# A change to a kernel

A Trainium2 kernel in raw Bass. Each change is traced through the code before it is run; then its result is given, and at the end why.

## The inputs

The reference program's inputs, by name, type and shape:

~~~text
L0_attn_x: float32 [1, 2048, 128]
L0_attn_Wqkv: float32 [128, 384]
L0_attn_bqkv: float32 [384]
L0_attn_Wout: float32 [128, 128]
L0_attn_bout: float32 [128]
L0_ffn_fast_b: float32 [16, 16]
L0_ffn_w_fc: float32 [512, 128]
L0_ffn_w_proj: float32 [128, 512]
L0_ffn_u: float32 [512, 16]
L0_ffn_v: float32 [16, 128]
L0_ffn_gate: float32 []
L1_attn_Wq: float32 [128, 128]
L1_attn_Wk: float32 [128, 128]
L1_attn_Wv: float32 [128, 128]
L1_attn_Wo: float32 [128, 128]
L1_ffn_wq: float32 [128, 128]
L1_ffn_wk: float32 [128, 128]
L1_ffn_wv: float32 [128, 128]
L1_ffn_wo: float32 [128, 128]
L1_ffn_w_router: float32 [128, 8]
L1_ffn_wg: float32 [8, 128, 384]
L1_ffn_wu: float32 [8, 128, 384]
L1_ffn_wd: float32 [8, 384, 128]
L1_ffn_g1: float32 [128]
L1_ffn_g2: float32 [128]
~~~

## The kernel

This version passes the check below. Parts that the changes do not touch are left out, as marked.

~~~python
from contextlib import ExitStack
import numpy as np
import concourse.bass as bass
from concourse import mybir
P = 128
S = 2048
T = S // P
H, D = 16, 8
HQ = 4
NQ = H // HQ
CH = 512
NC = S // CH
TC = CH // P
E = 8
HID = 384
HC = HID // P
F0 = 512
RANK = 16
STACK = 8 * D
KROWS = 96
Q_PARTS = (0, 1, 2, 0, 1, 2, 0, 1)
# ... lines 22 to 27 stand in the diff
AX = mybir.AxisListType
PAIR_OF_ONES = float(np.array([0x3F803F80], np.uint32).view(np.float32)[0])
FLOOR = -3.0e38
MASKED = -1.0e30
GROUPS = [(c, t) for c in range(NC) for t in range(TC * (c + 1))]
NG = len(GROUPS)
DIAG = [k for k, (c, t) in enumerate(GROUPS) if t >= TC * c]
LAST = [max(k for k, (c, t) in enumerate(GROUPS) if c == cc) for cc in range(NC)]
ALONE, PAIRED = 6, 3
RING = 4
def first_pass_order():
    order, late = [], []
    for cq in range(NC):
        for n, (g, i, kc) in enumerate((g, i, kc) for g in range(HQ) for i in range(TC) for kc in range(cq + 1)):
# ... lines 42 to 48 left out
LEAD = 60
# ... lines 50 to 54 left out
    _, cq, _, i, kc = UNITS[u]
# ... lines 56 to 59 left out
def first_pass_steps():
# ... lines 61 to 70 left out
    total = sum(unit_columns(u) for u in range(LEAD))
# ... lines 72 to 87 left out
class Chain:
    def __init__(self, eng, sem):
        self.eng, self.sem, self.n = eng, sem, 0
    def then(self, ins):
        self.n += 1
        ins.then_inc(self.sem, 1)
        self.eng.wait_ge(self.sem, self.n)
class Core:
    def __init__(self, nc, ctx):
        self.nc, self.ctx = nc, ctx
    def sb(self, name, shape, dt=F32):
        return self.ctx.enter_context(self.nc.sbuf_tensor(name, shape, dt))
    def sem(self, name):
        return self.ctx.enter_context(self.nc.semaphore(name))
    def dram(self, name, shape, dt):
        return self.nc.dram_tensor(name, shape, dt, kind="Internal").ap()
# ... lines 104 to 112 left out
def load(nc, core, tag, pairs):
    landed = core.sem(f"{tag}_landed")
    with nc.Block() as block:
        @block.sync
        def _(sp):
            for dst, src in pairs[0::2]:
                sp.dma_start(dst, src).then_inc(landed, 16)
            sp.wait_ge(landed, 16 * len(pairs))
        @block.scalar
        def _(act):
            for dst, src in pairs[1::2]:
                act.dma_start(dst, src).then_inc(landed, 16)
# ... lines 125 to 128 left out
        def _(pool):
            ch = Chain(pool, made)
            for name, word in (("qs", 0.0), ("ks", PAIR_OF_ONES)):
                ch.then(pool.memset(c[name][STACK:KROWS].rearrange("p a h t -> p (a h t)").bitcast(F32), word))
            ch.then(pool.memset(c["ident"][:], 0.0))
            ch.then(pool.memset(c["identb"][:], 0.0))
            ch.then(pool.memset(c["future"][:], 0.0))
            ch.then(pool.affine_select(out=c["ident"][:], in_=c["ident"][:], compare_op=ALU.not_equal, fill=1.0,
                                       base=0, pattern=[[-1, P]], channel_multiplier=1))
            ch.then(pool.affine_select(out=c["identb"][:], in_=c["identb"][:], compare_op=ALU.not_equal, fill=1.0,
                                       base=0, pattern=[[-1, P]], channel_multiplier=1))
            ch.then(pool.affine_select(out=c["future"][:], in_=c["future"][:], compare_op=ALU.is_ge, fill=MASKED,
                                       base=0, pattern=[[-1, P]], channel_multiplier=1))
def norm_transpose(nc, core, ps, ident, tag, src, tok, cols, rms_gain=None, eps=1e-5):
# ... lines 143 to 150 left out
    with nc.Block() as block:
        @block.vector
        def _(dve):
            ch = Chain(dve, chain)
            for t in range(T):
                last = dve.bn_stats(st[:, t, :], src[:, t, :])
            ch.then(last)
            for t in range(T):
                last = dve.bn_aggr(mv[:, t, :], st[:, t, :])
            ch.then(last)
            if rms_gain is None:
                dve.tensor_scalar(var[:], mv[:, :, 1], eps, None, ALU.add).then_inc(var_ready, 1)
            else:
                ch.then(dve.tensor_tensor(var[:], mv[:, :, 0], mv[:, :, 0], ALU.mult))
                dve.scalar_tensor_tensor(out=var[:], in0=mv[:, :, 1], scalar=eps, in1=var[:],
                                         op0=ALU.add, op1=ALU.add).then_inc(var_ready, 1)
            dve.wait_ge(root_ready, 1)
            ch.then(dve.reciprocal(rstd[:], root[:]))
            for t in range(T):
                if rms_gain is None:
                    dve.tensor_scalar(tok[:, t, :], src[:, t, :], mv[:, t, 0:1], rstd[:, t:t + 1],
                                      ALU.subtract, ALU.mult).then_inc(tok_ready, 1)
                else:
                    dve.scalar_tensor_tensor(out=tok[:, t, :], in0=src[:, t, :], scalar=rstd[:, t:t + 1],
                                             in1=rms_gain[:], op0=ALU.mult, op1=ALU.mult).then_inc(tok_ready, 1)
        @block.scalar
        def _(act):
            act.wait_ge(var_ready, 1)
            act.activation(root[:], var[:], ACT.Sqrt).then_inc(root_ready, 1)
            for n in range(NC):
                act.wait_ge(transposed, n + 1)
                act.copy(cols[:, n * CH:(n + 1) * CH], ps[:, n, :]).then_inc(moved, 1)
        @block.tensor
        def _(pe):
            for t in range(T):
                pe.wait_ge(tok_ready, t + 1)
                ins = pe.transpose(ps[:, t // TC, (t % TC) * P:(t % TC + 1) * P], tok[:, t, :], ident[:])
                if t % TC == TC - 1:
                    ins.then_inc(transposed, 1)
# ... lines 190 to 195 left out
def project_values(pe, ps, cols, wv, ready, free, v):
    for n in range(NC):
        for i in range(TC):
            t = n * TC + i
            ins = pe.matmul(ps[:, 4 + n, i * P:(i + 1) * P], cols[:, t * P:(t + 1) * P], wv, start=True, stop=True)
        ins.then_inc(ready, 1)
def qkv_plain(nc, core, ps, tag, cols, wqkv, bias, bias_v, values, parts_dram):
# ... lines 203 to 207 left out
    vmm, kb, split, stored = core.sem(f"{tag}_vmm"), core.sem(f"{tag}_kb"), core.sem(f"{tag}_split"), core.sem(f"{tag}_stored")
    with nc.Block() as block:
        @block.tensor
        def _(pe):
            for x in range(2):
                for n in range(NC):
                    if x:
                        pe.wait_ge(moved, n + 1)
                    pe.matmul(ps[:, n, :], wqkv[:, x * P:(x + 1) * P], cols[:, n * CH:(n + 1) * CH],
                              start=True, stop=True).then_inc(mm, 1)
            project_values(pe, ps, cols, wqkv[:, 2 * P:3 * P], vmm, None, None)
        @block.scalar
        def _(act):
            act.wait_ge(kb, 1)
            for x in range(2):
                for n in range(NC):
                    act.wait_ge(mm, x * NC + n + 1)
                    act.activation(flat[:, x, n * CH:(n + 1) * CH], ps[:, n, :], ACT.Identity,
                                   bias=(biask[:] if x else bias[:, 0:1]),
                                   scale=(SM_SCALE if x else 1.0)).then_inc(moved, 1)
        @block.vector
        def _(dve):
            ch = Chain(dve, chain)
            dve.tensor_scalar(biask[:], bias[:, 1:2], SM_SCALE, None, ALU.mult).then_inc(kb, 1)
            for x in range(2):
                dve.wait_ge(moved, NC * (x + 1))
                split_parts(dve, ch, flat[:, x, :], parts[:, x], rest[:]).then_inc(split, 1)
            for n in range(NC):
                dve.wait_ge(vmm, n + 1)
                dve.tensor_tensor(values[:, n * TC:(n + 1) * TC, :],
                                  ps[:, 4 + n, :].rearrange("p (a b) -> p a b", a=TC),
                                  bias_v[:].rearrange("p (o b) -> p o b", o=1).to_broadcast([P, TC, P]), ALU.add)
        @block.sync
        def _(sp):
            for x in range(2):
                sp.wait_ge(split, x + 1)
                sp.dma_start(parts_dram[x].rearrange("a p t -> p a t"), parts[:, x]).then_inc(stored, 16)
            sp.wait_ge(stored, 32)
def qkv_rope(nc, core, ps, tag, cols, wq, wqr, wk, wkr, wv, cos, sin, values, finish, k_scale, parts_dram=None,
# ... lines 247 to 250 left out
    vmm, split, stored = core.sem(f"{tag}_vmm"), core.sem(f"{tag}_split"), core.sem(f"{tag}_stored")
    vmoved = core.sem(f"{tag}_vmoved")
    parts = core.sb(f"{tag}_parts", [P, 2, 3, S], BF16) if parts_dram is not None else None
    with nc.Block() as block:
        @block.tensor
        def _(pe):
            for x, (w, wr) in enumerate(((wq, wqr), (wk, wkr))):
                for n in range(NC):
                    u = x * NC + n
                    if u >= 2:
                        pe.wait_ge(used, 2 * (u - 1))
                    for y, ww in enumerate((w, wr)):
                        ins = pe.matmul(ps[:, 2 * (u % 2) + y, :], ww, cols[:, n * CH:(n + 1) * CH],
                                        start=True, stop=True)
                    ins.then_inc(mm, 1)
            project_values(pe, ps, cols, wv, vmm, None, None)
        @block.vector
        def _(dve):
            ch = Chain(dve, chain)
            for x in range(2):
                s = k_scale if x else 1.0
                for n in range(NC):
# ... lines 273 to 275 left out
                    dve.scalar_tensor_tensor(out=flat[:, x, sl], in0=ps[:, 2 * (u % 2), :], scalar=s,
                                             in1=cos[:, sl], op0=ALU.mult, op1=ALU.mult).then_inc(used, 1)
                    dve.scalar_tensor_tensor(out=turn[:, sl], in0=ps[:, 2 * (u % 2) + 1, :], scalar=s,
                                             in1=sin[:, sl], op0=ALU.mult, op1=ALU.mult).then_inc(used, 1)
# ... lines 280 to 283 left out
                else:
                    split_parts(dve, ch, flat[:, x, :], parts[:, x], turn[:]).then_inc(split, 1)
                    dve.wait_ge(split, x + 1)
        @block.scalar
        def _(act):
            for n in range(NC):
                act.wait_ge(vmm, n + 1)
                act.copy(values[:, n * TC:(n + 1) * TC, :],
                         ps[:, 4 + n, :].rearrange("p (a b) -> p a b", a=TC)).then_inc(vmoved, 1)
        if parts_dram is not None:
            @block.sync
            def _(sp):
                for x in range(2):
                    sp.wait_ge(split, x + 1)
                    sp.dma_start(parts_dram[x].rearrange("a p t -> p a t"), parts[:, x]).then_inc(stored, 16)
                sp.wait_ge(stored, 32)
def attention(nc, core, ps, tag, parts_dram, values, c, ctxu, scratch):
    qs, ks = c["qs"], c["ks"]
# ... lines 302 to 311 left out
    nothing = core.sb(f"{tag}_nothing", [P, 8])
# ... lines 313 to 315 left out
    QB = HQ * S
# ... lines 317 to 320 left out
        def _(dve):
            dve.memset(part_max[:], FLOOR)
            dve.memset(ctxu[:, 0, :], 1.0)
            dve.memset(vq[:], 0.0).then_inc(prepared, 1)
            dve.wait_ge(prepared, 1)
            dve.memset(vq[:, :, :, D:D + 1], 1.0)
# ... lines 327 to 344 left out
    with nc.Block() as block:
        @block.sync
        def _(sp):
            def stage(j, buf):
# ... lines 349 to 354 left out
                sp.dma_start(qs2[STACK:STACK + 2, bass.ds(buf * QB, QB)],
                             qs2[STACK + 2:STACK + 4, bass.ds(buf * QB, QB)]).then_inc(staged, 16)
# ... lines 357 to 396 left out
        def _(pe):
            def first_unit(j, buf, u, alone):
                kind, cq = UNITS[u][:2]
                bank = first_bank(u, alone)
# ... lines 401 to 415 left out
                ins = pe.matmul(ps[:, bank, 0:w], qs2[0:KROWS, bass.ds(buf * QB + g * S + cq * CH + i * P, P)],
                                ks2[0:KROWS, bass.ds(buf * QB + g * S + kc * CH, w)], start=True, stop=not diagonal)
                if diagonal:
                    ins = pe.matmul(ps[:, bank, w - P:w], c["identb"][:], c["future"][:], start=False, stop=True)
# ... lines 420 to 428 left out
            def product(j, k):
# ... lines 430 to 436 left out
                for g in range(HQ):
                    ins = pe.matmul(ps[32 * g:32 * g + 32, O0, skip:CH], vq[:, t, g, :],
# ... lines 439 to 475 left out
        def _(act):
            def body(j):
                for k, (cq, t) in enumerate(GROUPS):
                    skip = max(0, t - TC * cq) * P
                    act.wait_ge(pv_done, j * NG + k + 1)
                    for g in range(HQ):
                        act.wait_ge(b_scored, j * HQ * NG + HQ * k + g + 1)
                        act.activation(probs[:, k % RING, g, skip:CH], ps[:, B0 + g, skip:CH],
                                       ACT.Exp).then_inc(exped, 1)
            with act.Fori(0, NQ) as j:
                body(j)
        @block.gpsimd
        def _(pool):
            def mask(j, n):
# ... lines 490 to 493 left out
                wait_apart(pool, exped, j * HQ * NG + HQ * k + 2 * HQ, ticks_pool)
                pool.affine_select(out=tri, in_=tri, compare_op=ALU.is_ge, fill=0.0, base=0,
                                   pattern=[[0, HQ], [1, P]], channel_multiplier=-1).then_inc(masked, 1)
            def scale(j):
                pool.wait_ge(rden_in, j * 64 + 64)
                ctx = ctx2[:, bass.ds(j * S, S)]
                pool.tensor_tensor(ctx, ctx, rrows[:], ALU.mult).then_inc(scaled, 1)
            pool.memset(nothing[:, 0:1], 0.0).then_inc(scaled, 1)
# ... lines 502 to 508 left out
        def _(dve):
            def place_values(j):
                dve.tensor_copy(vq[:, :, :, 0:D],
                                values[:].rearrange("p t (q d) -> p q t d", d=HQ * D)[:, bass.ds(j, 1)]
                                .rearrange("p o t (h d) -> p (o t) h d", h=HQ)).then_inc(v_placed, 1)
            def first_unit(j, alone, u):
                kind, cq = UNITS[u][:2]
                bank = first_bank(u, alone)
                dve.wait_ge(a_scored, j * NU + u + 1)
                if kind == "turn":
# ... lines 519 to 522 left out
                    dve.memset(nothing[:, 1:2], 0.0).then_inc(a_free, 1)
# ... lines 524 to 528 left out
                if (g, i, kc) == (HQ - 1, TC - 1, cq):
# ... lines 530 to 535 left out
                    dve.tensor_tensor(max_parts[:, cq, 1, :], neg_max[:, cq, :], max_parts[:, cq, 0, :],
                                      ALU.subtract).then_inc(neg_ready, 1)
# ... lines 538 to 555 left out
            dve.memset(nothing[:, 2:3], 0.0).then_inc(a_free, PAIRED)
            dve.memset(nothing[:, 3:4], 0.0).then_inc(exped, HQ)
            dve.memset(nothing[:, 4:5], 0.0).then_inc(pv_done, RING)
            dve.memset(nothing[:, 5:6], 0.0).then_inc(ctx_moved, 1)
            dve.memset(nothing[:, 6:7], 0.0).then_inc(max_stored, 16 * NC)
# ... lines 561 to 568 left out
def project_context(nc, core, ps, tag, ctxu, wo, base, out):
    done, chain = core.sem(f"{tag}_done"), core.sem(f"{tag}_read")
    with nc.Block() as block:
        @block.tensor
        def _(pe):
            for n in range(NC):
                for i in range(TC):
                    t = n * TC + i
                    for q in range(NQ):
                        ins = pe.matmul(ps[:, n, i * P:(i + 1) * P], ctxu[:, 1 + q, t * P:(t + 1) * P], wo[:, q, :],
                                        start=(q == 0), stop=(q == NQ - 1))
                ins.then_inc(done, 1)
        @block.vector
        def _(dve):
            for n in range(NC):
                dve.wait_ge(done, n + 1)
                sl = slice(n * TC, (n + 1) * TC)
                dve.tensor_tensor(out[:, sl, :], ps[:, n, :].rearrange("p (a b) -> p a b", a=TC), base[:, sl, :],
                                  ALU.add).then_inc(chain, 1)
def ffn0_weights(nc, core, ps, ident, w_fc, w_proj, fbT, v, uT, gate, fcT, projT):
    G = F0 // P
    sums = core.sb("f0_sums", [P, G + 1])
    scale = core.sb("f0_scale", [P, G + 1])
    half = core.sb("f0_half", [P, 2, G + 1])
    tern = core.sb("f0_tern", [P, 2, F0])
    low = core.sb("f0_low", [P, 2, F0])
    m1 = core.sb("f0_m1", [RANK, P])
    chain, made, small = core.sem("f0_chain"), core.sem("f0_made"), core.sem("f0_small")
    turned, m1_moved, lowrank = core.sem("f0_turned"), core.sem("f0_m1_moved"), core.sem("f0_lowrank")
    wide = [w_fc[:].rearrange("p a b -> p (a b)"), w_proj[:]]
    with nc.Block() as block:
        @block.vector
        def _(dve):
# ... lines 602 to 608 left out
            for x in range(2):
                for g in range(G):
# ... lines 611 to 618 left out
                    dve.tensor_scalar(tern[:, x, sl], tern[:, x, sl], scale[:, s:s + 1], None,
                                      ALU.mult).then_inc(made, 1)
            dve.wait_ge(small, 1)
            dve.tensor_copy(m1[:], ps[0:RANK, 2, 0:P]).then_inc(m1_moved, 1)
            dve.wait_ge(turned, 1)
# ... lines 624 to 629 left out
        def _(pe):
            pe.matmul(ps[0:RANK, 2, 0:P], fbT[:], v[:], start=True, stop=True).then_inc(small, 1)
            for x in range(2):
                for g in range(G):
                    pe.wait_ge(made, x * G + g + 1)
                    ins = pe.transpose(ps[:, x, g * P:(g + 1) * P], tern[:, x, g * P:(g + 1) * P], ident[:])
            ins.then_inc(turned, 1)
            pe.wait_ge(m1_moved, 1)
            pe.matmul(ps[:, 3, :], m1[:], uT[:], start=True, stop=True).then_inc(lowrank, 1)
def ffn0(nc, core, ps, cols, fcT, projT, acc):
    G = F0 // P
    relu = core.sb("ffn0_relu", [P, 2, G, CH])
    up, relued, squared, down, added = (core.sem(f"ffn0_{n}") for n in ("up", "relued", "squared", "down", "added"))
    with nc.Block() as block:
        @block.tensor
        def _(pe):
            for n in range(NC + 1):
                if n < NC:
                    for g in range(G):
                        if n:
                            pe.wait_ge(relued, (n - 1) * G + g + 1)
                        pe.matmul(ps[:, g, :], fcT[:, g * P:(g + 1) * P], cols[:, n * CH:(n + 1) * CH],
                                  start=True, stop=True).then_inc(up, 1)
                if n:
                    m = n - 1
                    pe.wait_ge(squared, n)
                    if m >= 2:
                        pe.wait_ge(added, m - 1)
                    for i in range(TC):
                        for g in range(G):
                            ins = pe.matmul(ps[:, 4 + m % 2, i * P:(i + 1) * P], relu[:, m % 2, g, i * P:(i + 1) * P],
                                            projT[:, g, :], start=(g == 0), stop=(g == G - 1))
                    ins.then_inc(down, 1)
        @block.scalar
        def _(act):
            for n in range(NC):
                if n >= 2:
                    act.wait_ge(down, n - 1)
                for g in range(G):
                    act.wait_ge(up, n * G + g + 1)
                    act.activation(relu[:, n % 2, g, :], ps[:, g, :], ACT.Relu).then_inc(relued, 1)
        @block.vector
        def _(dve):
            for n in range(NC + 1):
                if n < NC:
                    dve.wait_ge(relued, (n + 1) * G)
                    dve.tensor_tensor(relu[:, n % 2], relu[:, n % 2], relu[:, n % 2], ALU.mult).then_inc(squared, 1)
                if n:
                    m = n - 1
                    sl = slice(m * TC, (m + 1) * TC)
                    dve.wait_ge(down, n)
                    dve.tensor_tensor(acc[:, sl, :], ps[:, 4 + m % 2, :].rearrange("p (a b) -> p a b", a=TC),
                                      acc[:, sl, :], ALU.add).then_inc(added, 1)
def linear_attention(nc, core, ps, ident, qk, values, wo, blocks, acc):
# ... lines 684 to 692 left out
    turned, moved, summed, chain, weights, applied, normed, projected, ones_made, added = (core.sem(f"la_{n}") for n in names)
    with nc.Block() as block:
        @block.tensor
        def _(pe):
            for t in range(T):
                ins = pe.transpose(ps[:, t // TC, (t % TC) * P:(t % TC + 1) * P], qk[:, 1, t * P:(t + 1) * P], ident[:])
                if t % TC == TC - 1:
                    ins.then_inc(turned, 1)
# ... lines 701 to 704 left out
            for t in range(T):
                ins = pe.matmul(ps[:, 5, 0:1], ktok[:, t, :], ones[:], start=(t == 0), stop=(t == T - 1))
            ins.then_inc(summed, 1)
            pe.wait_ge(weights, 1)
            for n in range(NC):
# ... lines 710 to 712 left out
                pe.matmul(ps[:, 7, :], vk[:], qk[:, 0, n * CH:(n + 1) * CH], start=True, stop=True).then_inc(applied, 1)
            for n in range(NC):
                pe.wait_ge(normed, n + 1)
                for i in range(TC):
                    t = n * TC + i
                    ins = pe.matmul(ps[:, n, i * P:(i + 1) * P], att[:, t * P:(t + 1) * P], wo[:], start=True, stop=True)
                ins.then_inc(projected, 1)
        @block.scalar
        def _(act):
            for n in range(NC):
                act.wait_ge(turned, n + 1)
                act.copy(ktok[:, n * TC:(n + 1) * TC, :],
                         ps[:, n, :].rearrange("p (a b) -> p a b", a=TC)).then_inc(moved, 1)
        @block.vector
        def _(dve):
            ch = Chain(dve, chain)
            dve.memset(ones[:], 1.0).then_inc(ones_made, 1)
            dve.wait_ge(summed, 1)
            ch.then(dve.tensor_copy(ksum[:], ps[:, 5, 0:1]))
            ch.then(dve.tensor_tensor(vk[:], ps[:, 4, 0:P], blocks[:], ALU.mult))
            dve.tensor_scalar(kden[:], blocks[:], ksum[:, 0:1], None, ALU.mult).then_inc(weights, 1)
            for n in range(NC):
# ... lines 735 to 738 left out
                dve.tensor_tensor(att[:, sl], ps[:, 7, :], rden[:, sl], ALU.mult).then_inc(normed, 1)
            for n in range(NC):
                sl = slice(n * TC, (n + 1) * TC)
                dve.wait_ge(projected, n + 1)
                dve.tensor_tensor(acc[:, sl, :], ps[:, n, :].rearrange("p (a b) -> p a b", a=TC), acc[:, sl, :],
                                  ALU.add).then_inc(added, 1)
def route(nc, core, ps, cols, w_router, order, combine):
    shape = [P, T, E]
    logits, left, pick, first, second, ex = (core.sb(f"rt_{n}", shape) for n in
# ... lines 748 to 755 left out
    with nc.Block() as block:
        @block.tensor
        def _(pe):
            for t in range(T):
                ins = pe.matmul(ps[:, 0, t * E:(t + 1) * E], cols[:, t * P:(t + 1) * P], w_router[:], start=True, stop=True)
            ins.then_inc(scored, 1)
        @block.vector
        def _(dve):
            ch = Chain(dve, chain)
            def one_hot(values, top, out):
                ch.then(dve.tensor_reduce(top[:], values[:], AX.X, ALU.max))
                ch.then(dve.tensor_tensor(pick[:], values[:], wide(top), ALU.is_equal))
                ch.then(dve.tensor_tensor(pick[:], pick[:], order[:], ALU.mult))
# ... lines 769 to 771 left out
            ch.then(dve.tensor_copy(logits[:], ps[:, 0, 0:T * E].rearrange("p (t e) -> p t e", e=E)))
            one_hot(logits, best, first)
            ch.then(dve.scalar_tensor_tensor(out=left[:], in0=first[:], scalar=FLOOR, in1=logits[:],
                                             op0=ALU.mult, op1=ALU.add))
            one_hot(left, best2, second)
            dve.tensor_tensor(ex[:], logits[:], wide(best), ALU.subtract).then_inc(shifted, 1)
            ch.then(dve.tensor_tensor(first[:], first[:], second[:], ALU.add))
            dve.wait_ge(exped, 1)
            ch.then(dve.tensor_tensor(ex[:], ex[:], first[:], ALU.mult))
            ch.then(dve.tensor_reduce(tot[:], ex[:], AX.X, ALU.add))
            ch.then(dve.reciprocal(tot[:], tot[:]))
            ch.then(dve.tensor_tensor(combine[:], ex[:], wide(tot), ALU.mult))
        @block.scalar
# ... lines 785 to 901 stand in the diff
            return [(dst[32 * g:32 * g + D, :, :], wo.rearrange("(q g d) n -> g d q n", q=NQ, g=HQ)[g])
                    for g in range(HQ)]
        def zero(tag, tensors):
            z = core.sem(f"{tag}_zero")
            with nc.Block() as block:
                @block.vector
                def _(dve):
                    for t in tensors:
                        dve.memset(t[:], 0.0).then_inc(z, 1)
        with ExitStack() as ctx0:
            w0 = Core(nc, ctx0)
            wo = w0.sb("wo0", [P, NQ, P])
# ... lines 914 to 916 left out
            with ExitStack() as early:
                e0 = Core(nc, early)
# ... lines 919 to 922 left out
                load(nc, core, "l0", [
                    (x[:], tokens(a["x"])), (wqkv[:], a["Wqkv"]),
# ... lines 925 to 929 left out
                norm_transpose(nc, e0, ps, ident, "n0", x, xn, cols)
                with ExitStack() as proj:
                    qkv_plain(nc, Core(nc, proj), ps, "p0", cols, wqkv, bias, bias_v, values, parts_dram)
                ffn0_weights(nc, e0, ps, ident, w_fc, w_proj, fbT, v, uT, gate, fcT, projT)
                b = core.sem("bout_added")
                with nc.Block() as block:
                    @block.vector
                    def _(dve):
                        for t in range(T):
                            dve.tensor_tensor(x[:, t, :], x[:, t, :], bout[:], ALU.add).then_inc(b, 1)
                ffn0(nc, e0, ps, cols, fcT, projT, x)
            ctxu = w0.sb("ctx0", [P, NQ + 1, S])
# ... lines 942 to 948 stand in the diff
            zero("z1", [wo])
            with ExitStack() as early:
                e1 = Core(nc, early)
                wl = e1.sb("wl", [P, 6, P])
                wf = e1.sb("wf", [P, 5, P])
                g1 = e1.sb("g1", [P, P])
                cos, sin = e1.sb("cos", [P, S]), e1.sb("sin", [P, S])
                blocks = e1.sb("blocks", [P, P])
                load(nc, w1, "l1", [
                    *[(wl[:, i, :], a[n]) for i, n in enumerate(("Wq", "Wq_turned", "Wk", "Wk_turned", "Wv", "Wo"))],
                    *[(wf[:, i, :], a[n]) for i, n in enumerate(("wq", "wq_turned", "wk", "wk_turned", "wv"))],
                    (g1[:], a["g1"].partition_broadcast(P)), (blocks[:], a["blocks"]),
                    (cos[:], a["cos_pairs"]), (sin[:], a["sin_pairs"]), *quad_rows(a["wo"], wo)])
                norm_transpose(nc, e1, ps, ident, "n1", x, xn, cols)
                with ExitStack() as lin:
                    l1 = Core(nc, lin)
                    qk = l1.sb("la_qk", [P, 2, S])
                    qkv_rope(nc, l1, ps, "pl", cols, *(wl[:, i, :] for i in range(5)), cos, sin, values, "relu", 1.0, out=qk)
                    linear_attention(nc, l1, ps, ident, qk, values, wl[:, 5, :], blocks, x)
                load(nc, w1, "l2", [(cos[:], a["cos_halves"]), (sin[:], a["sin_halves"])])
                norm_transpose(nc, e1, ps, ident, "n2", xn, hid, cols, rms_gain=g1, eps=1e-6)
                qkv_rope(nc, e1, ps, "pf", cols, *(wf[:, i, :] for i in range(5)), cos, sin, values, "split", SM_SCALE,
                         parts_dram=parts_dram)
            ctxu = w1.sb("ctx1", [P, NQ + 1, S])
# ... lines 973 to 978 stand in the diff
            order, combine = w2.sb("order", [P, T, E]), w2.sb("combine", [P, T, E])
            s = w2.sem("hid_added")
            load(nc, w2, "l3", [
                (w_router[:], a["w_router"]),
                (g2[:], a["g2"].partition_broadcast(P)), (order[:], a["order"].partition_broadcast(P))])
            norm_transpose(nc, w2, ps, ident, "n3", hid, xn, cols, rms_gain=g2, eps=1e-6)
            with nc.Block() as block:
                @block.vector
# ... lines 987 to 999 stand in the diff
    ang = np.einsum("i,j->ij", t, f)
    cos, sin = np.cos(ang).T, np.sin(ang).T
    head = np.arange(P) % D
    sign_pairs = np.where(head % 2, 1.0, -1.0)[:, None].astype(np.float32)
    sign_halves = np.where(head >= D // 2, 1.0, -1.0)[:, None].astype(np.float32)
    return {"cos_pairs": cos[head // 2], "sin_pairs": sin[head // 2] * sign_pairs,
            "cos_halves": cos[head % (D // 2)], "sin_halves": sin[head % (D // 2)] * sign_halves,
            "blocks": (np.arange(P)[:, None] // D == np.arange(P)[None] // D).astype(np.float32),
            "order": np.tile(E - np.arange(E, dtype=np.float32), (T, 1))}
def kernel(**inputs):
    import concourse.bacc as _bacc
# ... lines 1011 to 1015 left out
    arrays = {
        "x": i["L0_attn_x"][0], "Wqkv": i["L0_attn_Wqkv"], "bqk": i["L0_attn_bqkv"][:2 * P].reshape(2, P).T,
        "bv": i["L0_attn_bqkv"][2 * P:], "Wout": i["L0_attn_Wout"],
        "bout": i["L0_attn_bout"], "fast_bT": i["L0_ffn_fast_b"].T, "w_fc": i["L0_ffn_w_fc"],
# ... lines 1020 to 1037 left out
~~~

## The check

Each version is built for the chip and then run in the instruction-level simulator with its race detector on. The run must end, and the outputs must be finite and agree with the reference within bounds. A version can fail by a data race, a semaphore race, a deadlock, NaN or inf, wrong values, a read of memory that it has not written, or a refusal by the build. The simulator fills memory that was never written with NaN and refuses most reads of bytes that still belong to an earlier tile. The race detector takes semaphore waits and drains, with what follows from them, as order. Queue order serves between TensorE's matmuls and transposes, except in the row-tile case below; on another engine it does not order a compute instruction's write after an earlier compute instruction's read, whatever the distance. It also counts as data races, when nothing orders them, two engines on one PSUM bank and 32-partition quadrant, reads included; two matmuls from different row tiles of one tiling mode into one bank and quadrant; and two Pool instructions in which different Q7 cores both read or both write the same 16 partitions, the cores being counted from each operand's start partition. A wait on an engine's compute instruction covers its earlier compute instructions. Most reads of SBUF or PSUM bytes last written under another tensor's name are refused, padding included.

## Change 1, to the kernel above

~~~diff
--- before.py
+++ after.py
@@ -22,6 +22,7 @@
 K_PARTS = (0, 0, 0, 1, 1, 1, 2, 2)
 SM_SCALE = float(1.0 / np.sqrt(D))
 F32 = mybir.dt.float32
+F32R = mybir.dt.float32r
 BF16 = mybir.dt.bfloat16
 ALU = mybir.AluOpType
 ACT = mybir.ActivationFunctionType
@@ -785,117 +786,196 @@
         def _(act):
             act.wait_ge(shifted, 1)
             act.activation(ex[:], ex[:], ACT.Exp).then_inc(exped, 1)
-def experts(nc, core, ps, cols, wg, wu, wd, combine, acc):
-    silu = core.sb("moe_silu", [P, 2, CH])
-    act_ = core.sb("moe_act", [P, 2, HC, CH])
-    names = ("gu", "silued", "mixed", "down", "added")
-    gu, silued, mixed, down, added = (core.sem(f"moe_{n}") for n in names)
-    W_UNIT = NC * HC
-    wcur = core.sb("moe_wcur", [P, 2, 2 * HID + HC * P])
-    w_placed = [core.sem(f"moe_w_placed{b}") for b in range(2)]
-    none = core.sb("moe_none", [P, 8])
-    combine_by_expert = core.sb("moe_combine", [P, E, T])
-    placed = core.sem("moe_placed")
-    with nc.Block() as block:
-        def weights(b):
-            return wcur[:, b, 0:HID], wcur[:, b, HID:2 * HID], wcur[:, b, 2 * HID:]
+def experts(nc, core, ps, ident, cols, wg, wu, wd, combine, rows_dram, acc, out):
+    W = 2 * HID + HC * P
+    UE = NC * HC
+    G = 3
+    raw = core.sb("moe_raw", [P, 2, W])
+    w_high, w_low = core.sb("moe_w_high", [P, 2, W], F32R), core.sb("moe_w_low", [P, 2, W], F32R)
+    c_high, c_low = core.sb("moe_c_high", [P, S], F32R), core.sb("moe_c_low", [P, S], F32R)
+    spread = core.sb("moe_spread", [P, 2, S])
+    silu, hidden = core.sb("moe_silu", [P, G, CH]), core.sb("moe_hidden", [P, G, CH])
+    h_high, h_low = core.sb("moe_h_high", [P, 2, HC, CH], F32R), core.sb("moe_h_low", [P, 2, HC, CH], F32R)
+    weighted = core.sb("moe_weighted", [P, 2, CH])
+    total = core.sb("moe_total", [P, S])
+    rows = core.sb("moe_rows", [E, S])
+    nothing = core.sb("moe_nothing", [P, 8])
+    names = ("turned", "rows_made", "rows_stored", "split", "gated", "silued", "mixed", "high_made", "low_made",
+             "down", "weigh", "added", "back", "summed", "stored", "c_split", "final")
+    (turned, rows_made, rows_stored, split, gated, silued, mixed, high_made, low_made,
+     down, weigh, added, back, summed, stored, c_split, final) = (core.sem(f"moe_{n}") for n in names)
+    placed = [core.sem(f"moe_placed{b}") for b in range(2)]
+    spread_in = [core.sem(f"moe_spread_in{b}") for b in range(2)]
+    D0 = 6
+    def three(pe, bank, high, low, x_high, x_low, first, last):
+        pe.matmul(bank, high, x_high, start=first, stop=False)
+        pe.matmul(bank, high, x_low, start=False, stop=False)
+        return pe.matmul(bank, low, x_high, start=False, stop=last)
+    with nc.Block() as block:
+        @block.sync
+        def _(sp):
+            def expert(n, b):
+                one = bass.ds(n, 1)
+                sp.dma_start(raw[:, b, 0:HID], wg[one].rearrange("o d h -> (o d) h")).then_inc(placed[b], 16)
+                sp.dma_start(raw[:, b, HID:2 * HID], wu[one].rearrange("o d h -> (o d) h")).then_inc(placed[b], 16)
+                sp.dma_start(raw[:, b, 2 * HID:].rearrange("p (c d) -> p c d", c=HC),
+                             wd[one].rearrange("o (c p) d -> p (o c) d", p=P)).then_inc(placed[b], 16)
+                return one
+            def spread_row(one, b):
+                sp.dma_start(spread[:, b, :], rows_dram[one].to_broadcast([P, S])).then_inc(spread_in[b], 16)
+            one = expert(0, 0)
+            for n in range(NC):
+                sp.wait_ge(rows_made, n + 1)
+            sp.dma_start(rows_dram, rows[:]).then_inc(rows_stored, 16)
+            sp.wait_ge(rows_stored, 16)
+            spread_row(one, 0)
+            with sp.Fori(0, E // 2) as pair:
+                e = pair * 2
+                for half in range(2):
+                    sp.wait_ge(split, e + half + 1)
+                    one = expert((e + half + 1) % E, 1 - half)
+                    sp.wait_ge(added, e * NC + half * NC + 2)
+                    spread_row(one, 1 - half)
+            for n in range(NC):
+                sp.wait_ge(final, n + 1)
+                sp.dma_start(out[n * CH:(n + 1) * CH, :].rearrange("(t p) d -> p t d", p=P),
+                             acc[:, n * TC:(n + 1) * TC, :]).then_inc(stored, 16)
+            sp.wait_ge(stored, 16 * NC)
         @block.tensor
         def _(pe):
-            def expert(e, half):
-                wgn, wun, _ = weights(half)
-                pe.wait_ge(w_placed[half], e * 24 + 48)
-                for n in range(NC):
-                    for h in range(HC):
-                        u = half * W_UNIT + n * HC + h
-                        b = 2 * (u % 2)
-                        pe.wait_ge(mixed, e * W_UNIT + u + 1)
-                        pe.matmul(ps[:, b, :], wgn[:, h * P:(h + 1) * P], cols[:, n * CH:(n + 1) * CH],
-                                  start=True, stop=True)
-                        pe.matmul(ps[:, b + 1, :], wun[:, h * P:(h + 1) * P], cols[:, n * CH:(n + 1) * CH],
-                                  start=True, stop=True).then_inc(gu, 1)
-                    if n:
-                        down_product(e, half, n - 1)
-                down_product(e, half, NC - 1)
-            def down_product(e, half, n):
-                d = half * NC + n
-                pe.wait_ge(mixed, e * W_UNIT + (d + 1) * HC + 2)
+            for t in range(T):
+                ins = pe.transpose(ps[0:E, t // TC, (t % TC) * P:(t % TC + 1) * P], combine[:, t, :], ident[:])
+                if t % TC == TC - 1:
+                    ins.then_inc(turned, 1)
+            pe.wait_ge(rows_made, NC)
+            pe.wait_ge(c_split, 1)
+            def down_product(e, d):
+                half, n = d // NC, d % NC
+                pe.wait_ge(low_made, e * UE + HC * (d + 1) + G)
                 pe.wait_ge(added, e * NC + d + 1)
-                _, _, wdn = weights(half)
-                for i in range(TC):
-                    for h in range(HC):
-                        ins = pe.matmul(ps[:, 4 + n % 2, i * P:(i + 1) * P], act_[:, n % 2, h, i * P:(i + 1) * P],
-                                        wdn[:, h * P:(h + 1) * P], start=(h == 0), stop=(h == HC - 1))
+                for h in range(HC):
+                    w = slice(2 * HID + h * P, 2 * HID + (h + 1) * P)
+                    ins = three(pe, ps[:, D0 + n % 2, :], w_high[:, half, w], w_low[:, half, w],
+                                h_high[:, n % 2, h, :], h_low[:, n % 2, h, :], h == 0, h == HC - 1)
                 ins.then_inc(down, 1)
             with pe.Fori(0, E // 2) as pair:
                 e = pair * 2
                 for half in range(2):
-                    expert(e, half)
-        @block.sync
-        def _(sp):
-            with sp.Fori(0, E // 2) as pair:
-                e = pair * 2
-                for half in range(2):
-                    sp.wait_ge(down, e * NC + NC * (half + 1))
-                    wgn, wun, wdn = weights(half)
-                    one = bass.ds(e + half, 1)
-                    sp.dma_start(wgn, wg[one].rearrange("o d h -> (o d) h")).then_inc(w_placed[half], 16)
-                    sp.dma_start(wun, wu[one].rearrange("o d h -> (o d) h")).then_inc(w_placed[half], 16)
-                    sp.dma_start(wdn.rearrange("p (c d) -> p c d", c=HC),
-                                 wd[one].rearrange("o (c p) d -> p (o c) d", p=P)).then_inc(w_placed[half], 16)
+                    pe.wait_ge(split, e + half + 1)
+                    for n in range(NC):
+                        x = slice(n * CH, (n + 1) * CH)
+                        for h in range(HC):
+                            u = half * UE + n * HC + h
+                            pe.wait_ge(mixed, e * UE + u + 1)
+                            for y in range(2):
+                                w = slice(y * HID + h * P, y * HID + (h + 1) * P)
+                                ins = three(pe, ps[:, 2 * (u % G) + y, :], w_high[:, half, w], w_low[:, half, w],
+                                            c_high[:, x], c_low[:, x], True, True)
+                            ins.then_inc(gated, 1)
+                        if half * NC + n:
+                            down_product(e, half * NC + n - 1)
+                down_product(e, 2 * NC - 1)
+            pe.wait_ge(added, E * NC + 2)
+            for t in range(T):
+                ins = pe.transpose(ps[:, t // TC, (t % TC) * P:(t % TC + 1) * P], total[:, t * P:(t + 1) * P], ident[:])
+                if t % TC == TC - 1:
+                    ins.then_inc(back, 1)
         @block.scalar
         def _(act):
+            for n in range(NC):
+                act.wait_ge(turned, n + 1)
+                act.copy(rows[:, n * CH:(n + 1) * CH], ps[0:E, n, :]).then_inc(rows_made, 1)
+            def high(e, u):
+                d = u // HC
+                act.wait_ge(mixed, e * UE + u + 1 + G)
+                if u % HC == 0:
+                    act.wait_ge(down, e * NC + d - 1 + 2 * NC)
+                act.copy(h_high[:, d % 2, u % HC, :], hidden[:, u % G, :]).then_inc(high_made, 1)
             with act.Fori(0, E // 2) as pair:
                 e = pair * 2
-                for u in range(2 * W_UNIT):
-                    act.wait_ge(gu, e * W_UNIT + u + 1)
-                    act.wait_ge(mixed, e * W_UNIT + u + 1)
-                    act.activation(silu[:, u % 2, :], ps[:, 2 * (u % 2), :], ACT.Silu).then_inc(silued, 1)
+                for u in range(2 * UE):
+                    act.wait_ge(gated, e * UE + u + 1)
+                    act.wait_ge(mixed, e * UE + u + 1)
+                    act.activation(silu[:, u % G, :], ps[:, 2 * (u % G), :], ACT.Silu).then_inc(silued, 1)
+                    if u:
+                        high(e, u - 1)
+                high(e, 2 * UE - 1)
+        @block.gpsimd
+        def _(pool):
+            with pool.Fori(0, E // 2) as pair:
+                e = pair * 2
+                for u in range(2 * UE):
+                    h_part = (slice(None), (u // HC) % 2, u % HC)
+                    pool.wait_ge(high_made, e * UE + u + 1)
+                    pool.tensor_tensor(h_low[h_part], hidden[:, u % G, :], h_high[h_part].bitcast(F32),
+                                       ALU.subtract).then_inc(low_made, 1)
         @block.vector
         def _(dve):
-            def add(e, half, n):
-                d = half * NC + n
+            def split_weights(count, b):
+                dve.tensor_copy(w_high[:, b, :], raw[:, b, :]).then_inc(weigh, 1)
+                dve.wait_ge(weigh, count)
+                dve.tensor_tensor(w_low[:, b, :], raw[:, b, :], w_high[:, b, :].bitcast(F32),
+                                  ALU.subtract).then_inc(split, 1)
+            def add(e, d):
+                half, n = d // NC, d % NC
+                x = slice(n * CH, (n + 1) * CH)
                 dve.wait_ge(down, e * NC + d + 1 + 2 * NC)
-                for i in range(TC):
-                    t = n * TC + i
-                    ins = dve.scalar_tensor_tensor(out=acc[:, t, :], in0=ps[:, 4 + n % 2, i * P:(i + 1) * P],
-                                                   scalar=combine2[:, bass.ds(e * T + half * T + t, 1)],
-                                                   in1=acc[:, t, :], op0=ALU.mult, op1=ALU.add)
-                ins.then_inc(added, 1)
-            combine2 = combine_by_expert[:].rearrange("p e t -> p (e t)")
-            dve.memset(none[:, 0:1], 0.0).then_inc(mixed, 2)
-            dve.memset(none[:, 1:2], 0.0).then_inc(added, 2)
-            dve.memset(none[:, 2:3], 0.0).then_inc(down, 2 * NC)
-            dve.tensor_copy(combine_by_expert[:], combine[:].rearrange("p t e -> p e t")).then_inc(placed, 1)
-            dve.wait_ge(placed, 1)
+                dve.tensor_tensor(weighted[:, n % 2, :], ps[:, D0 + n % 2, :], spread[:, half, x],
+                                  ALU.mult).then_inc(c_split, 1)
+                dve.wait_ge(c_split, e * NC + d + 2)
+                dve.tensor_tensor(total[:, x], total[:, x], weighted[:, n % 2, :], ALU.add).then_inc(added, 1)
+            dve.memset(total[:], 0.0)
+            dve.memset(nothing[:, 0:1], 0.0).then_inc(mixed, G)
+            dve.memset(nothing[:, 1:2], 0.0).then_inc(added, 2)
+            dve.memset(nothing[:, 2:3], 0.0).then_inc(down, 2 * NC)
+            dve.memset(nothing[:, 3:4], 0.0).then_inc(low_made, G)
+            dve.tensor_copy(c_high[:], cols[:]).then_inc(summed, 1)
+            dve.wait_ge(summed, 1)
+            dve.tensor_tensor(c_low[:], cols[:], c_high[:].bitcast(F32), ALU.subtract).then_inc(c_split, 1)
+            dve.wait_ge(placed[0], 48)
+            split_weights(1, 0)
+            dve.wait_ge(spread_in[0], 16)
             with dve.Fori(0, E // 2) as pair:
                 e = pair * 2
                 for half in range(2):
                     for n in range(NC):
                         for h in range(HC):
-                            u = half * W_UNIT + n * HC + h
-                            dve.wait_ge(silued, e * W_UNIT + u + 1)
-                            if h == 0:
-                                dve.wait_ge(down, e * NC + half * NC + n + 1 + 2 * NC - 2)
-                            dve.tensor_tensor(act_[:, n % 2, h, :], ps[:, 2 * (u % 2) + 1, :], silu[:, u % 2, :],
+                            u = half * UE + n * HC + h
+                            dve.wait_ge(silued, e * UE + u + 1)
+                            dve.wait_ge(low_made, e * UE + u + 1)
+                            dve.tensor_tensor(hidden[:, u % G, :], ps[:, 2 * (u % G) + 1, :], silu[:, u % G, :],
                                               ALU.mult).then_inc(mixed, 1)
-                        if n:
-                            add(e, half, n - 1)
-                    add(e, half, NC - 1)
+                        if half * NC + n:
+                            add(e, half * NC + n - 1)
+                        if n == 1:
+                            dve.wait_ge(placed[1 - half], pair * 48 + 48 * (half + 1))
+                            split_weights(e + half + 2, 1 - half)
+                            dve.wait_ge(spread_in[1 - half], pair * 16 + 16 * (half + 1))
+                add(e, 2 * NC - 1)
+            for n in range(NC):
+                t = slice(n * TC, (n + 1) * TC)
+                dve.wait_ge(back, n + 1)
+                dve.tensor_tensor(acc[:, t, :], ps[:, n, :].rearrange("p (a b) -> p a b", a=TC), acc[:, t, :],
+                                  ALU.add).then_inc(final, 1)
 def build(nc, a, out):
     with ExitStack() as outer:
         core = Core(nc, outer)
         ps = outer.enter_context(nc.psum_tensor("psum", [P, 8, CH], F32))
         c = {"ident": core.sb("ident", [P, P]), "identb": core.sb("identb", [P, P], BF16),
-             "future": core.sb("future", [P, P], BF16),
-             "qs": core.sb("qs", [P, 2, HQ, S], BF16), "ks": core.sb("ks", [P, 2, HQ, S], BF16)}
+             "future": core.sb("future", [P, P], BF16)}
         ident = c["ident"]
         x = core.sb("x", [P, T, P])
         xn = core.sb("xn", [P, T, P])
         cols = core.sb("cols", [P, S])
         values = core.sb("values", [P, T, P])
+        hid = core.sb("hid", [P, T, P])
+        attending = outer.enter_context(ExitStack())
+        stacks = Core(nc, attending)
+        c["qs"], c["ks"] = stacks.sb("qs", [P, 2, HQ, S], BF16), stacks.sb("ks", [P, 2, HQ, S], BF16)
         parts_dram = core.dram("parts", (2, 3, P, S), BF16)
         scratch = [[core.dram(f"maxima{n}", (NQ, NC, 2 * HQ * TC, P), BF16), core.dram(f"sums{n}", (NQ + 1, HQ, S), F32),
                     core.dram(f"rsums{n}", (NQ + 1, HQ, S), F32)] for n in range(2)]
+        rows_dram = core.dram("combine_rows", (E, S), F32)
         def tokens(ap):
             return ap.rearrange("(t p) d -> p t d", p=P)
         def quad_rows(wo, dst):
@@ -942,7 +1022,6 @@
             with ExitStack() as att:
                 attention(nc, Core(nc, att), ps, "a0", parts_dram, values, c, ctxu, scratch[0])
             project_context(nc, w0, ps, "o0", ctxu, wo, x, x)
-        hid = core.sb("hid", [P, T, P])
         with ExitStack() as ctx1:
             w1 = Core(nc, ctx1)
             wo = w1.sb("wo1", [P, NQ, P])
@@ -973,6 +1052,7 @@
             with ExitStack() as att:
                 attention(nc, Core(nc, att), ps, "a1", parts_dram, values, c, ctxu, scratch[1])
             project_context(nc, w1, ps, "o1", ctxu, wo, xn, hid)
+        attending.close()
         with ExitStack() as ctx2:
             w2 = Core(nc, ctx2)
             w_router, g2 = w2.sb("w_router", [P, E]), w2.sb("g2", [P, P])
@@ -987,13 +1067,7 @@
                 def _(dve):
                     dve.tensor_tensor(x[:], x[:], hid[:], ALU.add).then_inc(s, 1)
             route(nc, w2, ps, cols, w_router, order, combine)
-            experts(nc, w2, ps, cols, a["wg"], a["wu"], a["wd"], combine, x)
-            stored = w2.sem("out_stored")
-            with nc.Block() as block:
-                @block.sync
-                def _(sp):
-                    sp.dma_start(tokens(out), x[:]).then_inc(stored, 16)
-                    sp.wait_ge(stored, 16)
+            experts(nc, w2, ps, ident, cols, a["wg"], a["wu"], a["wd"], combine, rows_dram, x, out)
 def shape_tables():
     t = np.arange(S, dtype=np.float32)
     f = (1.0 / 10000.0 ** (np.arange(0, D, 2, dtype=np.float32) / D)).astype(np.float32)
~~~

### Trace

1. Hunks in order.
 - `F32R` name added.
 - `experts` rewritten. New SBUF: `raw`, `w_high/w_low`, `c_high/c_low`, `spread`, `silu`, `hidden`, `h_high/h_low`, `weighted`, `total`, `rows`, `nothing`. PSUM: gate/up banks 2*(u%3)+y (0..5), down banks 6 and 7. 17 named semaphores plus `placed[2]` and `spread_in[2]`. Engines: SP, PE, ACT, Pool, DVE.
 - `build`: `hid` allocated earlier; `qs`/`ks` moved to `attending`; `rows_dram` added.
 - `hid` removed after ctx0; `attending.close()` after ctx1.
 - Call of `experts` changed; the separate output block (`out_stored`) removed.

2. Constants: NC=4, HC=3, UE=12, G=3, W=768+384=1152. Seeds from DVE: mixed 3, added 2, down 8, low_made 3, c_split 1.

3. Start. PE transposes `combine[:, t, :]` [128,8] into `ps[0:E, t//4, ...]`, shape [8,128], partitions 0-7, banks 0..3. `combine` and `ident` come from earlier Blocks. ACT waits `turned, n+1` and copies bank n while PE writes n+1: different banks. PE waits `rows_made, NC` before reusing banks 0..3. SP waits rows_made 4, stores `rows`, waits rows_stored 16, then reads `rows_dram`. The DRAM read-after-write is closed by that wait. The row index is the expert and the column t*128+p, matching `cols`.

4. Gate/up for u. PE waits mixed >= u+1. After DVE finishes u-3 the count is 3+(u-2)=u+1, so banks 2*(u%3) and +1 are free; ACT's read of the even bank precedes that through `silued`. u=0,1,2 pass on the seed 3. In pair 1, u=0 asks 2*12+1=25, and mix 21 gives 3+22=25. ACT writes `silu[u%3]` after the same value, so DVE's read of u-3 is done.

5. `hidden[u%3]`: could DVE overwrite it before ACT or Pool has read it? DVE waits low_made >= e*UE+u+1, that is, Pool finished u-3. Pool waited on high_made for u-3, so ACT's read is covered too. ACT's `high(u)` waits mixed >= u+4, which is mix u itself. Closed in both directions.

6. `h_high[d%2]`: at u%3==0 ACT waits down >= e*NC+d+7. d=0 asks 7 and d=1 asks 8, both seeded; d=2 asks 9, down product 0. PE waited low_made before that product, so Pool's reads of the old `h_high` are ordered too. Pool writes `h_low` after high_made, hence after the same wait. Down product d waits low_made >= 3(d+1)+3: all three parts are made.

7. Banks 6/7: PE waits added >= d+1; add d-2 gives 2+(d-1)=d+1. DVE add d waits down >= d+9. While DVE reads one bank, PE writes the other. The down chain has start only at h==0's first matmul and stop at the last; gate groups hold three matmuls with one start, each in its own full bank. No second open group shares a bank.

8. Adds. c_split before add d is 1+d, after the multiply d+2: the wait matches. `weighted[n%2]` rewritten at d was read by the total add at d-2; the c_split wait at d-1 is on a later DVE instruction and covers it. `total` has its memset covered by `wait_ge(summed, 1)`; the same columns return four adds later.

9. Weights. SP before the loop loads expert 0 in buffer 0; DVE waits 48, weigh 1, split 1. Pair 0, half 0: SP waits split 1 and loads expert 1 into raw[1]; DVE at n==1 waits placed[1] 48, splits with count 2. Half 1: SP waits split 2, loads expert 2 into raw[0]; DVE waits placed[0] 96 = 48+48, count 3. Last: pair 3 half 1 gives (7+1)%8=0, an in-range reload; placed[0] reaches 48+192=240, exactly 3*48+96. Is w_high[1-half] still in use at n==1? DVE has just done add half*NC, so PE finished down product half*NC and all older ones, including the previous expert's last. Closed.

10. `spread[1-half]` was last read at add half*NC-1, count e*NC+half*NC+2: SP waits exactly that. DVE waits: spread_in[1] pair*16+16, spread_in[0] pair*16+32 with the first 16 before the loop. Each buffer has one transfer outstanding.

11. Deadlock? PE at block d: gates 3d..3d+2, then down d-1. That needs low 3d-1, hence `high(3d-1)`, which ACT does after silu 3d; PE has issued gate 3d. ACT's `high(3d)` needs down d-2, issued in the block before. DVE mixes block d, then add d-1. At n==1 DVE waits for SP, whose added value came at n==0's add or at the pair's end. The split for the next half comes at n==1 of this one. The tail has `high(e, 2*UE-1)` and `down_product(e, 2*NC-1)`. No cycle.

12. Semaphore races: `down` gets DVE's 8 and then PE's; PE starts after c_split 1, later than the DVE seed. `low_made` gets DVE's 3 and Pool's, which start after mixed 4. Ordered.

13. End. PE waits added 34 = 2+32, transposes `total` into banks 0..3; every reader of those banks is past. DVE waits back n+1, adds to `acc`, and SP stores after `final`; the removed output block's waits are replaced by `final` and `stored` 64. [d,token] turns into [token,d], matching `acc`.

14. Values. Down uses lhsT=wd[hid,d], rhs=h[hid,token], giving [d,token]. high*high+high*low+low*high drops only low*low. The router still uses F32 `cols`.

15. Legality. Both matmul operands are F32R, output 512 fp32 columns, one bank. Pool touches only SBUF. Every F32R tensor is written under its own F32R name. The Trainium skill does not give a builder rule for float32r producers or for `%` on a loop expression.

16. Space. `experts` holds 9216+18432+16384+16384+6144+6144+24576+4096+8192+8192+32=117792 B; the printed outer buffers hold 41984, giving 159776. Router and norm buffers are small; the "SBUF — State Buffer" page of the Trainium skill leaves about 208 KiB, with `qs`/`ks` (65536) released. Moving `hid` adds 8192 to ctx0, giving it the outer set that ctx1 already had.

17. `attending.close()`: qs/ks are the last printed SBUF allocations of `outer`, both attentions are past, and ctx1 is gone. Could a staging DMA into `qs` still be in flight? The staging loop and its waits are left out, so this stays unseen. In `experts` every new buffer is written before its first read.

18. Weighing: no printed line fails. The riskiest new access is DVE's rewrite of w_high[1-half] at n==1 while PE may still use the old expert; `dve.wait_ge(down, e * NC + d + 1 + 2 * NC)` in the add just before closes it. What remains is float32r acceptance and the unseen staging tail. The forecast is a pass.

Verdict before the run: it passes the check (chance of passing: 80 in 100).

### Result

The version passed the check.

## Why change 1 passed

A near version failed with a semaphore race:

~~~text
SemaphoreRace: SP (I-18150) increments semaphore 248:moe_placed0 from 48 to 64 and is not ordered after DVE (I-18926)'s wait for it >= 48, which can be met by SP (I-18141) (incremented it to 16), SP (I-18142) (incremented it to 32), SP (I-18143) (incremented it to 48) and also by SP (I-18142) (incremented it to 32), SP (I-18143) (incremented it to 48) and this update: on hardware the wait may pass after either.
~~~

From that version to this one (the hunks that bear on the fault; 3 others are left out):

~~~diff
--- before.py
+++ after.py
@@ -806,4 +806,5 @@
      down, weigh, added, back, summed, stored, c_split, final) = (core.sem(f"moe_{n}") for n in names)
     placed = [core.sem(f"moe_placed{b}") for b in range(2)]
+    spread_in = [core.sem(f"moe_spread_in{b}") for b in range(2)]
     D0 = 6
     def three(pe, bank, high, low, x_high, x_low, first, last):
@@ -822,5 +823,5 @@
                 return one
             def spread_row(one, b):
-                sp.dma_start(spread[:, b, :], rows_dram[one].to_broadcast([P, S])).then_inc(placed[b], 16)
+                sp.dma_start(spread[:, b, :], rows_dram[one].to_broadcast([P, S])).then_inc(spread_in[b], 16)
             one = expert(0, 0)
             for n in range(NC):
@@ -832,6 +833,7 @@
                 e = pair * 2
                 for half in range(2):
+                    sp.wait_ge(split, e + half + 1)
+                    one = expert((e + half + 1) % E, 1 - half)
                     sp.wait_ge(added, e * NC + half * NC + 2)
-                    one = expert((e + half + 1) % E, 1 - half)
                     spread_row(one, 1 - half)
             for n in range(NC):
@@ -933,4 +935,5 @@
             dve.wait_ge(placed[0], 48)
             split_weights(1, 0)
+            dve.wait_ge(spread_in[0], 16)
             with dve.Fori(0, E // 2) as pair:
                 e = pair * 2
@@ -943,10 +946,11 @@
                             dve.tensor_tensor(hidden[:, u % G, :], ps[:, 2 * (u % G) + 1, :], silu[:, u % G, :],
                                               ALU.mult).then_inc(mixed, 1)
-                        if n:
-                            add(e, half, n - 1)
+                        if half * NC + n:
+                            add(e, half * NC + n - 1)
                         if n == 1:
-                            dve.wait_ge(placed[1 - half], pair * 64 + 64 * (half + 1))
+                            dve.wait_ge(placed[1 - half], pair * 48 + 48 * (half + 1))
                             split_weights(e + half + 2, 1 - half)
-                    add(e, half, NC - 1)
+                            dve.wait_ge(spread_in[1 - half], pair * 16 + 16 * (half + 1))
+                add(e, 2 * NC - 1)
             for n in range(NC):
                 t = slice(n * TC, (n + 1) * TC)
~~~

The easiest place to break was DVE's `dve.wait_ge(placed[0], 48)` before `split_weights(1, 0)`. In the near version `spread_row` also incremented `placed[b]`. That row load, the fourth DMA on `placed[0]`, follows only SP's waits for `rows_made` and `rows_stored`, not one for DVE or for the three weight loads, so 48 could come from the second and third weight loads plus the spread row, with one load missing. The message names exactly this: SP (I-18150) raises 48 to 64 unordered after DVE's (I-18926) wait for 48.

Now the row increments `spread_in[b]`, so `placed[0]` can only reach 48 through all three loads.

Later rounds hold too. The next increments of `placed[0]` follow `sp.wait_ge(split, e + half + 1)` with value 2. That split comes after DVE's wait. `placed[1]` is next raised after split 3, past DVE's wait for 48. `spread_in[0]` is next raised after `added` 6, and `spread_in[1]` after 10. Both follow DVE's waits for 16.

The rule behind the message, where the increments are DMAs' as here: an increment that a wait does not count must be ordered after that wait or after the increments the wait counts. The Trainium skill's DMA page agrees: DMAs in flight on one semaphore can fill the count early. A simulator pass does not show chip behaviour (not run).

The trace in hindsight. Steps 9 and 10 came nearest to deciding: they recount `placed` (last wait 3*48+96 = 240, from five loads of 48) and `spread_in` (waits pair*16+16 and pair*16+32), with one spread transfer outstanding per buffer. Step 12, on semaphore races, tests `down` and `low_made` but not the unordered spread row against `placed[0]`, the risk the near version met. Step 15's doubt about float32r producers and `%` on a loop expression, and step 17's about the left-out staging tail, are settled for this build and checker by the pass.

To carry over. When a change puts several DMAs on one semaphore, check for every wait below the full total that each further increment is ordered after the wait or after the increments the wait counts; here the row load got its own semaphore, and the next weight loads, now issued ahead of the `added` wait, need their wait on `split`.
